# A change to a kernel

A Trainium2 kernel in raw Bass. Each change is traced through the code before it is run; then its result is given, and at the end why.

## The inputs

From the reference program:

~~~python
kernel_name = 'mk_flamingo_gated_d2_seqx_r8_1c8099'
~~~

The reference program's inputs, by name, type and shape:

~~~text
x: float32 [8, 128, 128]
ctx_1024: float32 [8, 128, 128]
mask_BxS2_bf0: bool [8, 128]
g_xattn: float32 [2]
g_ffn: float32 [2]
L0_xattn_Wq: float32 [128, 1024]
L0_xattn_Wk: float32 [128, 1024]
L0_xattn_Wv: float32 [128, 1024]
L0_xattn_Wo: float32 [1024, 128]
L0_xattn_bo: float32 [128]
L0_ffn_gate_w: float32 [12, 128]
L0_ffn_expert_bias: float32 [12]
L0_ffn_w1: float32 [8, 256, 128]
L0_ffn_w2: float32 [8, 128, 256]
L1_xattn_Wq: float32 [128, 128]
L1_xattn_bq: float32 [128]
L1_xattn_Wk: float32 [128, 128]
L1_xattn_bk: float32 [128]
L1_xattn_Wv: float32 [128, 128]
L1_xattn_bv: float32 [128]
L1_xattn_Wo: float32 [128, 128]
L1_xattn_bo: float32 [128]
L1_ffn_router_w: float32 [128, 8]
L1_ffn_router_b: float32 [8]
L1_ffn_routed_w1: float32 [8, 128, 64]
L1_ffn_routed_w3: float32 [8, 128, 64]
L1_ffn_routed_w2: float32 [8, 64, 128]
L1_ffn_shared_w1: float32 [2, 128, 64]
L1_ffn_shared_w3: float32 [2, 128, 64]
L1_ffn_shared_w2: float32 [2, 64, 128]
~~~

## The kernel

This version passes the check below. Parts that the changes do not touch are left out, as marked.

~~~python
import math
from contextlib import ExitStack
import numpy as np
import concourse.bass as bass
from concourse import mybir
F32 = mybir.dt.float32
F32R = mybir.dt.float32r
BF16 = mybir.dt.bfloat16
U8 = mybir.dt.uint8
ALU = mybir.AluOpType
ACT = mybir.ActivationFunctionType
X = mybir.AxisListType.X
P = 128
B = 8
T = B * P
HALF = T // 2
HB = B // 2
# ... lines 18 to 24 left out
E1, E1S = 8, 10
F1 = 64
C1 = E1S * F1 // P
# ... lines 28 to 30 left out
N1 = 2 * C1
MASKED = -float(2 ** 100)
EPS = 1e-5
def pair1(n):
    return (n % C1 - 1) % C1
def ring_order():
    uses = [("k", 0, 0), ("k", 0, 1), ("t", 0, 0), ("v", 0, 0), ("q", 0, 0), ("q", 0, 1), ("v", 0, 1)]
    for u in range(UNITS):
        s = u // 2 + 1
        if s < STEPS:
            uses += ([("k", s, 0), ("q", s, 0), ("k", s, 1)] if u % 2 == 0 else
                     [("q", s, 1), ("v", s, 0), ("v", s, 1)])
        uses += {4: [("t", 0, 1)], 12: [("t", 1, 0)], 13: [("l", 0, 0)], 14: [("k1", 0), ("k1", 1)],
                 15: [("v1", 0), ("v1", 1)]}.get(u, [])
        uses += {8: [("y0", 0, 0)], 9: [("y0", 0, 1)]}.get(u, [])
    for n in range(N0):
        uses += {0: [("y0", 1, 0)], 1: [("y0", 1, 1)], 5: [("t", 1, 1)], 6: [("l", 0, 1)], 10: [("t", 2, 0)],
# ... lines 48 to 59 stand in the diff
    return uses
RING = ring_order()
USE = {name: k for k, name in enumerate(RING)}
AREAS = [("s", 0, 0), ("s", 0, 1)]
for seq in range(B):
    AREAS += [("s", seq + 1, 0), ("s", seq + 1, 1)] if seq + 1 < B else []
    AREAS += [("t", seq, 0), ("t", seq, 1)]
AREA = {name: k for k, name in enumerate(AREAS)}
def build(nc, x, ctxT, mask, g_x, g_f, w0, wo0, bo0, gw0, gb0, f0w1, f0w2,
          wqk1, bqk1, wv1, bv1, wo1, bo1, gw1, gb1, f1w13, f1w2,
          ident, causal, k_rows, zeros, col_sel, pairs, rev0, rev1, out):
    with ExitStack() as ctx:
        def sb(name, shape, dt=F32):
            return ctx.enter_context(nc.sbuf_tensor(name, shape, dt))
        def sem(name):
            return ctx.enter_context(nc.semaphore(name))
        x_sb = sb("x_sb", [P, B, P])
        ctx_f = sb("ctx_f", [P, T])
        mask_u8 = sb("mask_u8", [P, T], U8)
        gates_in = sb("gates_in", [P, 4])
        id_sb = sb("id_sb", [P, P])
# ... lines 81 to 86 left out
        gw_sb = [sb("gw0_sb", [P, E0]), sb("gw1_sb", [P, E1])]
        gb_sb = [sb("gb0_sb", [P, E0]), sb("gb1_sb", [P, E1])]
        rev_sb = [sb("rev0_sb", [P, E0]), sb("rev1_sb", [P, E1])]
        maskb = sb("maskb", [P, B, P], BF16)
# ... lines 91 to 95 left out
        ctxT_lo = sb("ctxT_lo", [P, T], F32R)
        xn = sb("xn", [P, B, P])
        xnT = sb("xnT", [P, HALF])
        xnT_hi = sb("xnT_hi", [P, T], F32R)
        xnT_lo = sb("xnT_lo", [P, T], F32R)
        stats = sb("stats", [P, B, 6])
        mv = sb("mv", [P, B, 2])
        var_eps = sb("var_eps", [P, B])
        neg_half = sb("neg_half", [P, B])
        rstd = sb("rstd", [P, B])
        euler = sb("euler", [P, HB])
# ... lines 107 to 115 left out
        v0 = arena_f[:, 4 * T:6 * T].rearrange("p (s b n) -> p s b n", s=2, b=HB)
        v1pad = arena_f[:, 0:4 * T].rearrange("p (b i n) -> p b i n", b=B, i=4)
# ... lines 118 to 133 left out
        q1_hi = sb("q1_hi", [P, HALF], F32R)
        q1_lo = sb("q1_lo", [P, HALF], F32R)
        v1f = sb("v1f", [P, B, P])
        NM = sb("NM", [P, P])
        R1 = sb("R1", [P, P])
        oT1 = sb("oT1", [P, T])
        logit = sb("logit", [P, HB, E0])
# ... lines 141 to 151 stand in the diff
        f0_w2 = sb("f0_w2", [P, E0F, 2, P])
        f1_r = sb("f1_r", [P, 2, 2 * C1 * P], F32R)
        f1_hi, f1_lo = f1_r[:, 0], f1_r[:, 1]
        k1_hi, k1_lo = f1_r[:, 0, 0:T], f1_r[:, 1, 0:T]
        f1_w2 = sb("f1_w2", [P, C1, P])
# ... lines 157 to 160 left out
        SP, TP, OC, MB = (ctx.enter_context(nc.psum_tensor(n, [P, 2, 512], F32)) for n in ("SP", "TP", "OC", "MB"))
# ... lines 162 to 164 left out
        def seqs(h):
            return slice(HB * h, HB * (h + 1))
        def batch(b):
            return slice(P * b, P * (b + 1))
        def by_seq(ap):
            return ap.rearrange("p (b k) -> p b k", b=HB)
        def nth(n, h):
            return 2 * n + h + 1
        def area(*name):
            return AREA[name] % 3, AREA[name] // 3
        in_x = [sem("in_x0"), sem("in_x1")]
        in_ctx = [sem("in_ctx0"), sem("in_ctx1")]
        in_id, in_mask, in_misc, in_r0, in_f0, in_f0w2, in_wo, in_w1, in_wv1, in_r1, in_f1, in_f1w2 = (
            sem(n) for n in ("in_id", "in_mask", "in_misc", "in_r0", "in_f0", "in_f0w2", "in_wo", "in_w1", "in_wv1",
                             "in_r1", "in_f1", "in_f1w2"))
        in_rows = sem("in_rows")
        in_w0 = [sem("in_w0a"), sem("in_w0b")]
        consts, ctx_hi, ctx_lo, mask_done, tanh_done, bog_done, bqk_done = (
            sem(n) for n in ("consts", "ctx_hi", "ctx_lo", "mask_done", "tanh_done", "bog_done", "bqk_done"))
        w_first = sem("w_first")
        w_hi, w_lo, f0_his, f0_los, f1_his, f1_los, w1_his, w1_los = (
            sem(n) for n in ("w_hi", "w_lo", "f0_his", "f0_los", "f1_his", "f1_los", "w1_his", "w1_los"))
        full = [sem("full0"), sem("full1")]
        logit_in = sem("logit_in")
        q_ready, k_ready, v_ready = sem("q_ready"), sem("k_ready"), sem("v_ready")
        scores, masked, maxed, shifted, turned, expd, o_full, o_sum, o_done = (
            sem(n) for n in ("scores", "masked", "maxed", "shifted", "turned", "expd", "o_full", "o_sum", "o_done"))
        stat, rstds, normed_, hi_, lo_, flat_, biased, res = (
            sem(n) for n in ("stat", "rstd", "xn", "xhi", "xlo", "xflat", "biased", "res"))
        diff, ediff, gated = ([sem(f"{n}{i}") for i in range(2)] for n in ("diff", "ediff", "gated"))
        h_full, hid_done, y_full, added = (sem(n) for n in ("h_full", "hid_done", "y_full", "added"))
        k1_his, k1_los, v1_done, v1_clear, v1_pad, k_moved = (
            sem(n) for n in ("k1_his", "k1_los", "v1_done", "v1_clear", "v1_pad", "k_moved"))
        warm_set = sem("warm_set")
        row_made, row_sent, row_moved = sem("row_made"), sem("row_sent"), sem("row_moved")
        k_sent, q_sent = sem("k_sent"), [sem("q_sent0"), sem("q_sent1")]
        q1_his, q1_los = sem("q1_his"), sem("q1_los")
        q_moved = [sem(f"q_moved{i}") for i in range(4)]
# ... lines 203 to 208 stand in the diff
        order = {e: [sem(f"{e}_order"), 0] for e in ("dve", "pool")}
        def link(eng, name, ins):
            c = order[name]
            c[1] += 1
            ins.then_inc(c[0], 1)
            eng.wait_ge(c[0], c[1])
        def ring(name):
            return MB[:, USE[name] % 2, :]
        def wait_full(eng, name):
# ... lines 218 to 224 stand in the diff
                    "b": (up1, 2 * a + 2)}[kind]
        def area_read(kind, b, j):
            return (maxed1 if kind == "s" else expd1), 2 * b + j + 1
        block = ctx.enter_context(nc.Block())
        @block.sync
        def _(sp):
            def spread(dst, src, n, s):
                sp.dma_start(dst, src.rearrange("(a t) -> a t", a=1).to_broadcast([P, n])).then_inc(s, 16)
            xt = x.rearrange("b t d -> t b d")
            sp.dma_start(x_sb[:, seqs(0), :], xt[:, seqs(0), :]).then_inc(in_x[0], 16)
            sp.dma_start(w0_raw[:, 0], w0[0]).then_inc(in_w0[0], 16)
            sp.dma_start(id_sb[:], ident).then_inc(in_id, 16)
            sp.dma_start(causal_sb[:], causal).then_inc(in_mask, 16)
            spread(mask_u8[:], mask, T, in_mask)
            sp.dma_start(x_sb[:, seqs(1), :], xt[:, seqs(1), :]).then_inc(in_x[1], 16)
            sp.dma_start(ctx_f[:, half(1)], ctxT[:, half(1)]).then_inc(in_ctx[1], 16)
# ... lines 241 to 292 left out
            sp.dma_start(pair_raw, pairs).then_inc(in_pairs, 16)
# ... lines 294 to 310 left out
        def _(pool):
            g = nc.gpsimd
            def const(dst, value):
                g.memset(dst, value).then_inc(consts, 1)
            def rstd_of(n, h):
                pool.wait_ge(stat, nth(n, h))
                if n == h == 0:
                    pool.wait_ge(consts, 1)
                link(pool, "pool", g.tensor_scalar(var_eps[:, seqs(h)], mv[:, seqs(h), 1], EPS, None, ALU.add))
                g.tensor_tensor(rstd[:, seqs(h)], var_eps[:, seqs(h)], neg_half[:, seqs(h)], ALU.pow
                                ).then_inc(rstds, 1)
            def split_w0(gr, part):
                sl = slice(0, 512) if part == 0 else slice(512, 768)
                pool.wait_ge(w_hi, 2 * gr + part + 1)
                g.tensor_tensor(w0_lo[:, gr, sl], w0_raw[:, gr % 2, sl], w0_hi[:, gr, sl].bitcast(F32), ALU.subtract
                                ).then_inc(w_lo, 1)
            def split_f0(piece):
                sl = slice(512 * piece, 512 * (piece + 1))
                pool.wait_ge(f0_his, piece + 1)
                g.tensor_tensor(f0_lo[:, sl], ew_raw[:, sl], f0_hi[:, sl].bitcast(F32), ALU.subtract
                                ).then_inc(f0_los, 1)
            def split_f1(piece):
                sl = slice(320 * piece, 320 * (piece + 1))
                pool.wait_ge(f1_his, piece + 1)
                g.tensor_tensor(f1_lo[:, sl], ew_raw[:, sl], f1_hi[:, sl].bitcast(F32), ALU.subtract
                                ).then_inc(f1_los, 1)
            def add_bias(n, h):
                pool.wait_ge(normed_, HB * nth(n, h))
                pool.wait_ge(bog_done, 2)
                g.tensor_tensor(x_sb[:, seqs(h), :], x_sb[:, seqs(h), :],
                                bog[:, n // 2].unsqueeze(1).to_broadcast([P, HB, P]), ALU.add).then_inc(biased, 1)
            def shift(u, b):
                pool.wait_ge(maxed, 2 * u + b + 1)
                g.tensor_tensor(S_sb[:, b], S_sb[:, b], nmax[:, b].unsqueeze(2).to_broadcast([P, H4, P]), ALU.add
                                ).then_inc(shifted, 1)
            def best_difference(n, h):
                pool.wait_ge(diff[n], h + 1)
# ... lines 348 to 353 stand in the diff
            const(row_of[:], 0.0)
            const(NM[:], 0.0)
            pool.wait_ge(consts, 4)
            for b in range(2):
# ... lines 358 to 360 left out
            hooks = {0: [lambda: split_w0(2, 0), lambda: split_w0(2, 1)],
# ... lines 362 to 365 left out
            for u in range(UNITS):
                shift(u, 0)
                shift(u, 1)
                for hook in hooks.get(u, ()):
# ... lines 370 to 375 left out
            hooks = {0: [lambda: add_bias(2, 1)], 2: [lambda: split_f1(0), lambda: split_f1(1)],
                     3: [lambda: split_f1(2), lambda: split_f1(3)], 7: [lambda: rstd_of(3, 0)]}
            for b in range(B):
                for hook in hooks.get(b, ()):
# ... lines 380 to 384 left out
        def _(act):
            sc = nc.scalar
            def split_ctx(h):
                act.wait_ge(in_ctx[h], 16)
                sc.activation(ctxT_hi[:, half(h)], ctx_f[:, half(h)], ACT.Copy).then_inc(ctx_hi, 1)
            def split_w0(gr, part):
                sl = slice(0, 512) if part == 0 else slice(512, 768)
                act.wait_ge(in_w0[gr % 2], 16 * (gr // 2 + 1))
                sc.activation(w0_hi[:, gr, sl], w0_raw[:, gr % 2, sl], ACT.Copy).then_inc(w_hi, 1)
            def split_f0(piece):
                sl = slice(512 * piece, 512 * (piece + 1))
                act.wait_ge(in_f0, 16)
                sc.activation(f0_hi[:, sl], ew_raw[:, sl], ACT.Copy).then_inc(f0_his, 1)
            def split_f1(piece):
# ... lines 399 to 402 left out
                sc.activation(f1_hi[:, sl], ew_raw[:, sl], ACT.Copy).then_inc(f1_his, 1)
# ... lines 404 to 408 left out
            def xnT_hi_copy(n, h):
                name = ("t", n, h)
                wait_full(act, name)
                sc.activation(xnT_hi[:, half(h)], ring(name), ACT.Copy).then_inc(hi_, 1)
# ... lines 413 to 434 left out
            def exp0(u, b):
# ... lines 436 to 438 left out
                sc.activation(PT[:, b], TP[:, b, :].rearrange("p (h q) -> p h q", h=H4), ACT.Exp).then_inc(expd, 1)
            def keys1(h):
# ... lines 441 to 444 left out
                sc.activation(k1_hi[:, half(h)], ring(name), ACT.Identity, bias=bqk[:, 1:2]).then_inc(k1_his, 1)
            def key_rows():
                act.wait_ge(in_rows, 16)
                act.wait_ge(row_made, 1)
                sc.activation(k1_hi, k1_lo.bitcast(F32), ACT.Identity, bias=k_rows_sb[:, 0:1]).then_inc(row_made, 1)
            def queries1(h):
# ... lines 451 to 454 left out
                sc.activation(q1_hi[:], ring(name), ACT.Identity, bias=bqk[:, 0:1]).then_inc(q1_his, 1)
            def values1(h, i):
                act.wait_ge(v1_done, h + 1)
                act.wait_ge(v1_clear, 16)
                heads = slice(HB * h, HB * (h + 1)), slice(None), slice(DH1 * i, DH1 * (i + 1))
                sc.activation(v1pad[:, :, i].rearrange("p b (j d) -> p b j d", j=4)[:, *heads],
                              v1f[:].rearrange("p b (j d) -> p b j d", j=4)[:, *heads], ACT.Copy).then_inc(v1_pad, 1)
            def silu0(n, c):
# ... lines 463 to 465 left out
                bank = (SP, TP)[n % 2]
                sc.activation(hid[:, n % 2, c, :], bank[:, c, :], ACT.Silu).then_inc(hid_done, 1)
            def exp1(b, j):
# ... lines 469 to 474 left out
                ins = sc.activation(PT1[b % 3][:, 2 * j:2 * j + 2], SLOT[slot][:].rearrange("p j (i q) -> p j i q", i=4),
                                    ACT.Exp)
                ins.then_inc(expd1, 1)
            def silu_1(n):
# ... lines 479 to 481 left out
                bank = (OC, SP)[n % 2]
                sc.activation(hid[:, n % 2, 0, :], bank[:, 0, :], ACT.Silu).then_inc(silu1, 1)
            def gates_hi(h):
                name = ("g", h)
                wait_full(act, name)
                if h:
# ... lines 488 to 494 stand in the diff
            act.dma_start(ctx_f[:, half(0)], ctxT[:, half(0)]).then_inc(in_ctx[0], 16)
            split_w0(0, 0)
            split_ctx(0)
            split_w0(0, 1)
            keys0(0, 0)
            keys0(0, 1)
            xnT_hi_copy(0, 0)
# ... lines 502 to 509 left out
            sc.activation(tanh_g[:], gates_in[:], ACT.Tanh).then_inc(tanh_done, 1)
            hooks = {0: [lambda: split_w0(2, 0), lambda: split_w0(2, 1)], 2: [lambda: split_w0(3, 0), lambda: split_w0(3, 1)],
                     4: [lambda: xnT_hi_copy(0, 1)], 5: [key_rows],
                     6: [lambda: split_f0(0)], 7: [lambda: split_f0(1)], 8: [lambda: split_f0(2)],
                     9: [lambda: split_f0(3)], 10: [lambda: split_w1(0), lambda: split_w1(1)],
                     12: [lambda: xnT_hi_copy(1, 0)], 14: [lambda: keys1(0), lambda: keys1(1)]}
            for u in range(UNITS):
# ... lines 517 to 526 left out
                for hook in hooks.get(u, ()):
# ... lines 528 to 530 left out
            hooks = {5: [lambda: xnT_hi_copy(1, 1)],
                     6: [lambda: values1(0, 0), lambda: values1(0, 1)], 7: [lambda: values1(0, 2), lambda: values1(0, 3)],
                     8: [lambda: values1(1, 0), lambda: values1(1, 1)], 9: [lambda: values1(1, 2), lambda: values1(1, 3)], 10: [lambda: xnT_hi_copy(2, 0)], 11: [lambda: queries1(0)]}
            for n in range(N0):
                silu0(n, 0)
                silu0(n, 1)
                for hook in hooks.get(n, ()):
                    hook()
            hooks = {0: [lambda: xnT_hi_copy(2, 1)], 1: [lambda: queries1(1)],
                     2: [lambda: split_f1(0), lambda: split_f1(1)], 3: [lambda: split_f1(2), lambda: split_f1(3)],
                     4: [pair_rows]}
            for b in range(B):
                for hook in hooks.get(b, ()):
                    hook()
# ... lines 545 to 551 stand in the diff
                    hook()
        @block.vector
        def _(dve):
            v = nc.vector
            def statistics(n, h):
                if n == 0:
                    dve.wait_ge(in_x[h], 16)
                for b in range(HB * h, HB * (h + 1)):
                    ins = v.bn_stats(stats[:, b, :], x_sb[:, b, :])
                link(dve, "dve", ins)
                for b in range(HB * h, HB * (h + 1)):
                    ins = v.bn_aggr(mv[:, b, :], stats[:, b, :])
                ins.then_inc(stat, 1)
            def normed(n, h):
                dve.wait_ge(rstds, nth(n, h))
                dve.wait_ge(stat, nth(n, h))
                for b in range(HB * h, HB * (h + 1)):
                    v.scalar_tensor_tensor(xn[:, b, :], x_sb[:, b, :], mv[:, b, 0:1], rstd[:, b:b + 1].to_broadcast([P, P]),
# ... lines 570 to 580 stand in the diff
                                ).then_inc(ctx_lo, 1)
            def split_w0(part):
                sl = slice(0, 512) if part == 0 else slice(512, 768)
                dve.wait_ge(w_hi, part + 1)
                v.tensor_tensor(w0_lo[:, 0, sl], w0_raw[:, 0, sl], w0_hi[:, 0, sl].bitcast(F32), ALU.subtract
                                ).then_inc(w_first, 1)
            def make_mask(h):
                dve.wait_ge(in_mask, 32)
                v.scalar_tensor_tensor(maskb[:, seqs(h), :], by_seq(mask_u8[:, half(h)]), MASKED,
                                       causal_sb[:].unsqueeze(1).to_broadcast([P, HB, P]), ALU.mult, ALU.min
# ... lines 591 to 595 left out
            def add_mask(u, b):
# ... lines 597 to 601 left out
                v.tensor_tensor(S_sb[:, b].rearrange("p (r a) k -> p r a k", r=2),
                                SP[:, :, 2 * P * b:2 * P * (b + 1)].rearrange("p r (a k) -> p r a k", a=2),
                                maskb[:, HB * h + 2 * w + b, :].unsqueeze(1).unsqueeze(1).to_broadcast([P, 2, 2, P]), ALU.add
# ... lines 605 to 610 left out
            def normalise(u):
# ... lines 612 to 619 left out
                v.transpose(R[:].rearrange("p (m r) -> p m r", r=32),
                            rsumT[:].rearrange("p b c -> p (b c)").unsqueeze(2).to_broadcast([P, 8, 32])).then_inc(o_sum, 1)
# ... lines 622 to 624 left out
                v.tensor_tensor(oT[:, 2 * g:2 * g + 2, 2 * P * w:2 * P * (w + 1)],
                                OC[:, 0, :].rearrange("p (a q) -> p a q", a=2),
                                R[:].unsqueeze(1).to_broadcast([P, 2, 2 * P]), ALU.mult).then_inc(o_done, 1)
            def residual(n, h, w):
                name = ("y0" if n == 0 else "y1", h, w)
                b = HB * h + 2 * w
                wait_full(dve, name)
                dve.wait_ge(biased, nth(n, h))
                ins = v.scalar_tensor_tensor(x_sb[:, b:b + 2, :], ring(name)[:, 0:2 * P].rearrange("p (b d) -> p b d", b=2),
                                             tanh_g[:, n:n + 1], x_sb[:, b:b + 2, :], ALU.mult, ALU.add)
                ins.then_inc(res, 1)
            def stats_after(n, h):
                dve.wait_ge(res, 2 * nth(n // 2, h))
                statistics(n, h)
            def route_best(n, h, parts=(0, 1)):
                ne = E0 if n == 0 else E1
                t_ = lambda k: rt[:, k, :, 0:ne]
                wide = lambda ap: ap.unsqueeze(2).to_broadcast([P, HB, ne])
                over = lambda r: r[:].unsqueeze(1).to_broadcast([P, HB, ne])
                L = logit[:, :, 0:ne]
                def first_best(src, best, onehot):
                    link(dve, "dve", v.tensor_reduce(rs[:, best, :], src, X, ALU.max))
                    link(dve, "dve", v.tensor_tensor(t_(2), src, wide(rs[:, best, :]), ALU.is_equal))
                    link(dve, "dve", v.tensor_tensor(t_(2), t_(2), over(rev_sb[n]), ALU.mult))
                    link(dve, "dve", v.tensor_reduce(rs[:, 7, :], t_(2), X, ALU.max))
                    link(dve, "dve", v.tensor_tensor(t_(onehot), t_(2), wide(rs[:, 7, :]), ALU.is_equal))
                if 0 in parts:
# ... lines 652 to 655 left out
                    v.tensor_tensor(L, ring(name)[:, 0:HB * ne].rearrange("p (b e) -> p b e", e=ne), over(gb_sb[n]), ALU.add
                                    ).then_inc(logit_in, 1)
                    dve.wait_ge(logit_in, nth(n, h))
                    first_best(L, 0, 0)
                if 1 in parts:
                    link(dve, "dve", v.scalar_tensor_tensor(t_(3), t_(0), -3.0e38, L, ALU.mult, ALU.add))
                    first_best(t_(3), 1, 1)
                    v.tensor_tensor(rs[:, 2, :], rs[:, 1, :], rs[:, 0, :], ALU.subtract).then_inc(diff[n], 1)
            def route_gates(n, h):
# ... lines 665 to 671 stand in the diff
                if n == 0:
                    link(dve, "dve", v.tensor_scalar(rs[:, 5, :], rs[:, 5, :], tanh_g[:, 2:3], None, ALU.mult))
                link(dve, "dve", v.tensor_tensor(rs[:, 6, :], rs[:, 5, :], rs[:, 3, :], ALU.mult))
                v.tensor_tensor(t_(4), t_(0), wide(rs[:, 5, :]), ALU.mult)
# ... lines 676 to 682 stand in the diff
                    for b in range(HB * h, HB * (h + 1)):
                        ins = v.scalar_tensor_tensor(x_sb[:, b, :], xn[:, b, :], wzero[:, b:b + 1], x_sb[:, b, :],
                                                     ALU.mult, ALU.add)
                    link(dve, "dve", ins)
            def expert0(n):
# ... lines 688 to 691 left out
                for t in range(HB):
                    b = HB * h + t
                    ins = v.scalar_tensor_tensor(x_sb[:, b, :], OC[:, n % 2, batch(t)], gate0[:, b, e:e + 1], x_sb[:, b, :],
                                                 ALU.mult, ALU.add)
# ... lines 696 to 703 left out
            def split_w1(j):
                sl = slice(P * j, P * (j + 1))
                dve.wait_ge(w1_his, j + 1)
                v.scalar_tensor_tensor(w1_lo[:, sl], w1_raw[:, sl], SCALE1 if j == 0 else 1.0, w1_hi[:, sl].bitcast(F32),
                                       ALU.mult, ALU.subtract).then_inc(w1_los, 1)
            def keys1(h):
                name = ("k1", h)
                dve.wait_ge(k1_his, h + 1)
                ins = v.scalar_tensor_tensor(k1_lo[:, half(h)], ring(name), bqk[:, 1:2], k1_hi[:, half(h)].bitcast(F32),
                                             ALU.add, ALU.subtract)
                ins.then_inc(k1_los, 1)
            def queries1(h):
                name = ("q1", h)
                dve.wait_ge(q1_his, h + 1)
                ins = v.scalar_tensor_tensor(q1_lo[:], ring(name), bqk[:, 0:1], q1_hi[:].bitcast(F32),
                                             ALU.add, ALU.subtract)
                ins.then_inc(q1_los, 1)
            def values1(h):
# ... lines 722 to 724 left out
                ins = v.tensor_tensor(v1f[:, seqs(h), :], by_seq(ring(name)),
                                      bv1_sb[:].unsqueeze(1).to_broadcast([P, HB, P]), ALU.add)
# ... lines 727 to 733 left out
            def shift1(b):
# ... lines 735 to 738 left out
                v.tensor_tensor(q1s[:, :, batch(b)], q1s[:, :, batch(b)].bitcast(F32),
                                ring(name)[:, 0:P].unsqueeze(1).to_broadcast([P, 4, P]), ALU.add).then_inc(shifted1, 1)
            def normalise1(b):
# ... lines 742 to 745 left out
                v.reciprocal(R1[:], ring(name)[:, P:2 * P]).then_inc(o_sum1, 1)
                dve.wait_ge(o_sum1, b + 1)
                ins = v.tensor_tensor(oT1[:, batch(b)], ring(name)[:, 0:P], R1[:], ALU.mult)
                ins.then_inc(o_done1, 1)
            def hidden1(n):
                h, c = n // C1, pair1(n)
                dve.wait_ge(silu1, n + 1)
                if n > 1:
                    dve.wait_ge(y1_full, n - 1)
                bank = (OC, SP)[n % 2]
                ins = v.tensor_tensor(hid[:, n % 2, 1, :], hid[:, n % 2, 0, :], bank[:, 1, :], ALU.mult)
                if c == C1 - 1:
                    ins.then_inc(up1, 2)
                else:
                    ins.then_inc(up1, 1)
                    wait_full(dve, ("b", n))
                    dve.wait_ge(up1, 2 * n + 1)
# ... lines 763 to 769 stand in the diff
                dve.wait_ge(y1_full, C1 * (h + 1))
                v.scalar_tensor_tensor(xn[:, b:b + 2, :], TP[:, h, 2 * P * w:2 * P * (w + 1)].rearrange("p (b d) -> p b d", b=2),
                                       tanh_g[:, 3:4], x_sb[:, b:b + 2, :], ALU.mult, ALU.add).then_inc(fin, 1)
            statistics(0, 0)
            split_w0(0)
            split_ctx(0)
            normed(0, 0)
            split_w0(1)
            xnT_lo_copy(0, 0)
            make_mask(0)
            hooks = {1: [lambda: split_ctx(1)], 2: [lambda: statistics(0, 1), output_bias], 3: [lambda: normed(0, 1)],
                     4: [lambda: xnT_lo_copy(0, 1)], 5: [lambda: make_mask(1)],
                     10: [lambda: stats_after(1, 0), bias_qk],
                     11: [lambda: split_w1(0), lambda: split_w1(1), lambda: normed(1, 0)],
                     12: [lambda: xnT_lo_copy(1, 0)], 13: [lambda: route_best(0, 0, (0,))],
                     14: [lambda: route_best(0, 0, (1,)), lambda: keys1(0), lambda: keys1(1)],
                     15: [lambda: values1(0), lambda: values1(1), lambda: route_gates(0, 0)]}
            for u in range(UNITS):
                if u in (9, 10):
                    residual(0, 0, u - 9)
# ... lines 790 to 795 left out
                for hook in hooks.get(u, ()):
                    hook()
            normalise(UNITS - 1)
            hooks = {0: [lambda: residual(0, 1, 0)], 1: [lambda: residual(0, 1, 1), lambda: stats_after(1, 1)],
                     3: [lambda: normed(1, 1)], 4: [lambda: xnT_lo_copy(1, 1)],
                     5: [lambda: route_best(0, 1, (0,))], 6: [lambda: route_best(0, 1, (1,))],
                     7: [lambda: stats_of_sum(0), lambda: route_gates(0, 1)], 8: [lambda: normed(2, 0)],
                     9: [lambda: xnT_lo_copy(2, 0)], 10: [lambda: queries1(0)]}
            for n in range(N0):
                expert0(n)
                for hook in hooks.get(n, ()):
                    hook()
            stats_of_sum(1)
            dve.wait_ge(consts, 6)
            max1(0, 0)
# ... lines 811 to 818 stand in the diff
                    hook()
                if b + 1 < B:
                    max1(b + 1, 0)
                    max1(b + 1, 1)
                for hook in mid.get(b, ()):
# ... lines 824 to 826 left out
                for hook in late.get(b, ()):
                    hook()
            normalise1(B - 2)
            xnT_lo_copy(3, 0)
            normalise1(B - 1)
# ... lines 832 to 840 stand in the diff
                hidden1(n)
                for hook in hooks.get(n, ()):
                    hook()
            finish(1, 0)
            finish(1, 1)
        @block.tensor
        def _(pe):
            mm = nc.tensor.matmul
# ... lines 849 to 856 left out
            def done(name, ins):
                ins.then_inc(full[USE[name] % 2], 1)
            def three(out_, w, m, start=True, stop=True):
                mm(out_, w[0], m[0], start=True, stop=False)
                mm(out_, w[0], m[1], start=False, stop=False)
                return mm(out_, w[1], m[0], start=False, stop=True)
            def keep_clock(dst, times):
                for _ in range(times):
                    ins = mm(dst, warm_sb[:, 0:P], warm_sb[:, 0:dst.shape[-1]], start=True, stop=True)
                return ins
            def fill_wait(b):
                name = ("w", b)
                done(name, keep_clock(take(name)[:, 0:256], 16))
            def xn_transposes(n, h):
                name = ("t", n, h)
                bank = take(name)
                pe.wait_ge(normed_, HB * nth(n, h))
                if n == h == 0:
                    pe.wait_ge(in_id, 16)
                for b in range(HB):
                    ins = nc.tensor.transpose(bank[:, batch(b)], xn[:, HB * h + b, :], id_sb[:])
                done(name, ins)
# ... lines 879 to 883 left out
            def keys0(s, p):
                h, g = s // G, s % G
                name = ("k", s, p)
                bank = take(name)
# ... lines 888 to 892 left out
            def queries0(s, p):
                h, g = s // G, s % G
                name = ("q", s, p)
                bank = take(name)
                if g == 0:
                    pe.wait_ge(lo_, nth(0, h))
                c = slice(P * p, P * (p + 1))
                done(name, three(bank, (w0_hi[:, g, c], w0_lo[:, g, c]), (xnT_hi[:, half(h)], xnT_lo[:, half(h)])))
            def values0(s, w):
                h, g = s // G, s % G
                name = ("v", s, w)
                bank = take(name)
# ... lines 905 to 950 left out
            def output0(h, w):
                name = ("y0", h, w)
                bank = take(name)
# ... lines 954 to 959 left out
            def logits(n, h):
                name = ("l", n, h)
                bank = take(name)
                ne = E0 if n == 0 else E1
                pe.wait_ge(flat_, nth(n, h))
# ... lines 965 to 968 left out
            def hidden0(n):
                h, e = n // E0F, n % E0F
                if n == 0:
                    pe.wait_ge(f0_los, 4)
                    pe.wait_ge(masked, 2 * UNITS)
                    pe.wait_ge(lo_, nth(1, 0))
# ... lines 975 to 978 left out
                if n == E0F:
                    pe.wait_ge(lo_, nth(1, 1))
# ... lines 981 to 997 left out
            def keys1(h):
                name = ("k1", h)
                bank = take(name)
                pe.wait_ge(w1_los, 2)
                done(name, three(bank, (w1_hi[:, P:2 * P], w1_lo[:, P:2 * P]), (ctxT_hi[:, half(h)], ctxT_lo[:, half(h)])))
            def values1(h):
                name = ("v1", h)
                bank = take(name)
# ... lines 1006 to 1009 left out
            def queries1(h):
                name = ("q1", h)
                bank = take(name)
                pe.wait_ge(lo_, nth(2, h))
# ... lines 1014 to 1035 left out
            def turned1(b, j):
                slot = slot_for("t", b, j)
                pe.wait_ge(shifted1, b + 1)
                for i in range(4):
                    for r in range(2):
                        rows = slice(32 * (2 * j + r), 32 * (2 * j + r + 1))
                        ins = mm(SLOT[slot][:, r, batch(i)], k1s[rows, i, batch(b)], q1s[rows, i, batch(b)],
                                 start=True, stop=True)
                ins.then_inc(slot_full[slot], 1)
            def maxima1(b):
                name = ("m", b)
                bank = take(name)
# ... lines 1048 to 1051 left out
            def outputs1(b):
                bank = take(("o", b))
                pe.wait_ge(expd1, 2 * (b + 1))
                pe.wait_ge(v1_pad, 4 * (b // HB + 1))
                for i in range(4):
                    for j in range(4):
                        rows = slice(32 * j, 32 * (j + 1))
                        mm(bank[rows, 0:P], v1pad[:, b, i, rows], PT1[b % 3][:, j, i, :], start=(i == 0), stop=(i == 3))
                for i in range(4):
                    for j in range(4):
                        rows = slice(32 * j, 32 * (j + 1))
                        ins = mm(bank[rows, P:2 * P], col_sel_sb[:, i, rows], PT1[b % 3][:, j, i, :],
                                 start=(i == 0), stop=(i == 3))
                done(("o", b), ins)
            def output1(h, w):
                name = ("y1", h, w)
                bank = take(name)
                pe.wait_ge(o_done1, HB * h + 2 * w + 2)
                for b in range(2):
                    ins = mm(bank[:, batch(b)], oT1[:, batch(HB * h + 2 * w + b)], wo1_sb[:], start=True, stop=True)
                done(name, ins)
            def hidden1(n):
                h, c = n // C1, pair1(n)
                if n == 0:
                    pe.wait_ge(f1_los, 4)
                    pe.wait_ge(lo_, nth(3, 0))
                    pe.wait_ge(*area_read("t", B - 2, 1))
                elif n == 1:
                    pe.wait_ge(*area_read("t", B - 1, 0))
                elif n > 1:
                    pe.wait_ge(up1, 2 * (n - 1))
                    if n == C1:
                        pe.wait_ge(lo_, nth(3, 1))
                for k in range(2):
                    o = slice(2 * P * c + P * k, 2 * P * c + P * (k + 1))
                    ins = three((OC, SP)[n % 2][:, k, :], (f1_hi[:, o], f1_lo[:, o]), (xnT_hi[:, half(h)], xnT_lo[:, half(h)]))
                ins.then_inc(h1_full, 1)
            def expert1(n):
                h, c = n // C1, pair1(n)
                first, last = n % C1 == 0, n % C1 == C1 - 1
                pe.wait_ge(up1, 2 * (n + 1))
                if n == 0:
                    pe.wait_ge(in_f1w2, 16)
                    pe.wait_ge(*area_read("t", B - 1, 1))
                for t in range(HB):
                    ins = mm(TP[:, h, batch(t)], hid[:, n % 2, 1, batch(t)], f1_w2[:, c, :],
                             start=(first and t == 0), stop=last, skip_group_check=True)
                ins.then_inc(y1_full, 1)
            def gates_turn(h):
# ... lines 1101 to 1110 stand in the diff
                bank = take(name)
# ... lines 1112 to 1119 stand in the diff
            keys0(0, 1)
            xn_transposes(0, 0)
            values0(0, 0)
            queries0(0, 0)
            queries0(0, 1)
            values0(0, 1)
            hooks = {4: [lambda: xn_transposes(0, 1)], 12: [lambda: xn_transposes(1, 0)], 13: [lambda: logits(0, 0)],
                     14: [lambda: keys1(0), lambda: keys1(1)], 15: [lambda: values1(0), lambda: values1(1)]}
            pe.wait_ge(consts, 6)
            for u in range(UNITS + 1):
# ... lines 1130 to 1149 left out
                for hook in hooks.get(u, ()):
# ... lines 1151 to 1159 left out
            hooks = {0: [lambda: output0(1, 0)], 1: [lambda: output0(1, 1)], 5: [lambda: xn_transposes(1, 1)],
                     6: [lambda: logits(0, 1)], 10: [lambda: xn_transposes(2, 0)], 11: [lambda: queries1(0)]}
            for n in range(N0):
                for hook in hooks.get(n, ()):
                    hook()
                if n + 1 < N0:
# ... lines 1166 to 1172 stand in the diff
            for b in range(B):
                maxima1(b)
                if b + 1 < B:
                    if b:
                        scores1(b + 1, 0)
# ... lines 1178 to 1183 stand in the diff
                    fill_wait(b)
                turned1(b, 0)
                turned1(b, 1)
                if b == 0:
                    queries1(1)
            outputs1(B - 2)
            xn_transposes(3, 0)
# ... lines 1191 to 1203 stand in the diff
                    logits(1, 1)
                if n + 1 < N1:
                    hidden1(n + 1)
                if n == 4:
                    gates_turn(1)
                expert1(n)
def kernel(**inp):
    import numpy as np
    import concourse.bacc as bacc
    from concourse.bass_utils import run_bass_kernel_spmd as run
    a = {k: np.asarray(v) for k, v in inp.items()}
    t = np.ascontiguousarray
    w0 = np.stack([a[f"L0_xattn_W{n}"].reshape(P, G, 256) for n in "qkv"], 2).reshape(P, G, 768).transpose(1, 0, 2)
    wo0 = a["L0_xattn_Wo"].reshape(G, H4, 2, 32, P).transpose(0, 2, 1, 3, 4).reshape(8, P, P)
    f1 = lambda n: (np.concatenate([a[f"L1_ffn_routed_{n}"], a[f"L1_ffn_shared_{n}"]])
                    .reshape(C1, 2, P, F1).transpose(0, 2, 1, 3).reshape(C1, P, P))
    w2 = np.concatenate([a["L1_ffn_routed_w2"], a["L1_ffn_shared_w2"]]).reshape(C1, P, P)
# ... lines 1221 to 1227 stand in the diff
        "g_x": a["g_xattn"], "g_f": a["g_ffn"],
        "w0": t(w0), "wo0": t(wo0), "bo0": a["L0_xattn_bo"],
        "gw0": t(a["L0_ffn_gate_w"].T), "gb0": a["L0_ffn_expert_bias"],
        "f0w1": t(a["L0_ffn_w1"].transpose(0, 2, 1)),
        "f0w2": t(a["L0_ffn_w2"].reshape(E0F, P, 2, P).transpose(0, 3, 2, 1).reshape(E0F, P, 2 * P)),
        "wqk1": t(np.concatenate([a["L1_xattn_Wq"].T, a["L1_xattn_Wk"].T], 1)),
        "bqk1": t(np.stack([a["L1_xattn_bq"], a["L1_xattn_bk"]], 1)),
# ... lines 1235 to 1237 left out
        "f1w13": t(np.concatenate([f1("w1"), f1("w3")], 2)), "f1w2": w2,
        "ident": np.eye(P, dtype=np.float32),
        "causal": np.where(row[None, :] > row[:, None], MASKED, 0.0).astype(np.float32),
        "k_rows": k_rows, "zeros": np.zeros(4 * T, np.float32), "col_sel": col_sel, "pairs": pairs,
        "rev0": np.arange(E0, 0, -1).astype(np.float32), "rev1": np.arange(E1, 0, -1).astype(np.float32),
# ... lines 1243 to 1246 left out
    out = nc.dram_tensor("out_x", (B, P, P), F32, kind="ExternalOutput").ap()
# ... lines 1248 to 1250 left out
~~~

## The check

Each version is built for the chip and then run in the instruction-level simulator with its race detector on. The run must end, and the outputs must be finite and agree with the reference within bounds. A version can fail by a data race, a semaphore race, a deadlock, NaN or inf, wrong values, a read of memory that it has not written, or a refusal by the build. The simulator fills memory that was never written with NaN and refuses most reads of bytes that still belong to an earlier tile.

## Change 1, to the kernel above

~~~diff
--- before.py
+++ after.py
@@ -48,12 +48,12 @@
                  11: [("q1", 0)]}.get(n, [])
     for b in range(B):
         uses.append(("m", b))
-        uses += {0: [("t", 2, 1)], 6: [("y1", 0, 0), ("y1", 0, 1)]}.get(b, [])
+        uses += {0: [("t", 2, 1)], 7: [("y1", 0, 0), ("y1", 0, 1)]}.get(b, [])
         uses.append(("o", b - 2) if b > 1 else ("w", b))
         uses += [("q1", 1)] if b == 0 else []
     uses += [("o", B - 2), ("t", 3, 0), ("o", B - 1), ("l", 1, 0)]
-    uses += [("y1", 1, 0), ("y1", 1, 1), ("g", 0), ("t", 3, 1)]
-    for n in range(1, N1):
+    uses += [("y1", 1, 0), ("y1", 1, 1), ("g", 0), ("b", 1), ("t", 3, 1)]
+    for n in range(2, N1):
         if pair1(n) < C1 - 1:
             uses.append(("b", n))
         uses += {2: [("l", 1, 1)], 4: [("g", 1)]}.get(n, [])
@@ -141,11 +141,11 @@
         rt = sb("rt", [P, 6, HB, E0])
         rs = sb("rs", [P, 8, HB])
         gate0 = sb("gate0", [P, B, E0])
-        gate1 = sb("gate1", [P, HB, E1])
+        gate1 = sb("gate1", [P, HB, 2, 32])
         wzero = sb("wzero", [P, B])
-        gateT_hi, gateT_lo = q1_hi[0:E1, :], q1_lo[0:E1, :]
-        pair_raw = ctx_f[0:E1, 0:(C1 - 1) * P].rearrange("p (c n) -> p c n", n=P)
-        pair_sel = ctxT_lo[0:E1, 0:(C1 - 1) * P].rearrange("p (c n) -> p c n", n=P)
+        gateT = q1_hi
+        pair_raw = ctx_f[:, 0:(C1 - 1) * P].rearrange("p (c n) -> p c n", n=P)
+        pair_sel = ctxT_lo[:, 0:(C1 - 1) * P].rearrange("p (c n) -> p c n", n=P)
         ew_raw = sb("ew_raw", [P, 2 * E0F * P])
         f0_hi = sb("f0_hi", [P, 2 * E0F * P], F32R)
         f0_lo = sb("f0_lo", [P, 2 * E0F * P], F32R)
@@ -203,6 +203,7 @@
         slot_full = [sem(f"slot_full{i}") for i in range(3)]
         maxed1, shifted1, expd1, o_sum1, o_done1 = (
             sem(n) for n in ("maxed1", "shifted1", "expd1", "o_sum1", "o_done1"))
+        gate_clear = sem("gate_clear")
         gate_hi, gate_lo, pairs_done, in_pairs = sem("gate_hi"), sem("gate_lo"), sem("pairs_done"), sem("in_pairs")
         h1_full, silu1, up1, y1_full = (sem(n) for n in ("h1_full", "silu1", "up1", "y1_full"))
         fin, stored = sem("fin"), sem("stored")
@@ -218,7 +219,7 @@
             eng.wait_ge(full[USE[name] % 2], USE[name] // 2 + 1)
         def ring_read(kind, a, b=0):
             return {"k": (k_ready, 2 * a + b + 1), "q": (q_ready, 2 * a + b + 1), "v": (v_ready, 2 * a + b + 1),
-                    "t": (flat_, nth(a // 2, b)) if a % 2 else (lo_, nth(a, b)), "l": (logit_in, nth(a, b)),
+                    "t": (lo_, nth(a, b)), "l": (logit_in, nth(a, b)),
                     "y0": (res, 2 * a + b + 1), "y1": (res, 4 + 2 * a + b + 1),
                     "k1": (k1_los, a + 1), "v1": (v1_done, a + 1), "q1": (q1_los, a + 1),
                     "m": (shifted1, a + 1), "o": (o_done1, a + 1), "g": (gate_lo, a + 1),
@@ -348,6 +349,7 @@
                 g.tensor_tensor(rs[:, 3, :], euler[:], rs[:, 2, :], ALU.pow).then_inc(ediff[n], 1)
             g.memset(warm_sb[:], 0.0).then_inc(warm_set, 1)
             const(neg_half[:], -0.5)
+            g.memset(gate1[:], 0.0).then_inc(gate_clear, 1)
             g.memset(k1_lo.bitcast(F32), 0.0).then_inc(row_made, 1)
             rstd_of(0, 0)
             const(euler[:], math.e)
@@ -488,7 +490,7 @@
                     act.wait_ge(up1, 2 * C1)
                 else:
                     act.wait_ge(q_sent[1], 48)
-                sc.activation(gateT_hi, ring(name)[0:E1, :], ACT.Copy).then_inc(gate_hi, 1)
+                sc.activation(gateT[0:64, :], ring(name)[0:64, :], ACT.Copy).then_inc(gate_hi, 1)
             def pair_rows():
                 act.wait_ge(in_pairs, 16)
                 sc.activation(pair_sel, pair_raw, ACT.Copy).then_inc(pairs_done, 1)
@@ -545,7 +547,7 @@
                 exp1(b, 0)
                 exp1(b, 1)
             xnT_hi_copy(3, 0)
-            hooks = {1: [lambda: gates_hi(0), lambda: xnT_hi_copy(3, 1)], 5: [lambda: gates_hi(1)]}
+            hooks = {1: [lambda: gates_hi(0)], 2: [lambda: xnT_hi_copy(3, 1)], 5: [lambda: gates_hi(1)]}
             for n in range(N1):
                 silu_1(n)
                 for hook in hooks.get(n, ()):
@@ -570,11 +572,12 @@
                                            ALU.subtract, ALU.mult).then_inc(normed_, 1)
             def xnT_lo_copy(n, h):
                 name = ("t", n, h)
+                if n % 2:
+                    wait_full(dve, name)
+                    v.tensor_copy(xnT[:], ring(name)).then_inc(flat_, 1)
                 dve.wait_ge(hi_, nth(n, h))
                 ins = v.tensor_tensor(xnT_lo[:, half(h)], ring(name), xnT_hi[:, half(h)].bitcast(F32), ALU.subtract)
                 ins.then_inc(lo_, 1)
-                if n % 2:
-                    v.tensor_copy(xnT[:], ring(name)).then_inc(flat_, 1)
             def split_ctx(h):
                 dve.wait_ge(ctx_hi, h + 1)
                 v.tensor_tensor(ctxT_lo[:, half(h)], ctx_f[:, half(h)], ctxT_hi[:, half(h)].bitcast(F32), ALU.subtract
@@ -665,7 +668,6 @@
                 ne = E0 if n == 0 else E1
                 t_ = lambda k: rt[:, k, :, 0:ne]
                 wide = lambda ap: ap.unsqueeze(2).to_broadcast([P, HB, ne])
-                dst = gate0[:, seqs(h), :] if n == 0 else gate1[:]
                 dve.wait_ge(ediff[n], h + 1)
                 link(dve, "dve", v.tensor_scalar(rs[:, 4, :], rs[:, 3, :], 1.0, None, ALU.add))
                 link(dve, "dve", v.reciprocal(rs[:, 5, :], rs[:, 4, :]))
@@ -676,7 +678,13 @@
                 link(dve, "dve", v.tensor_tensor(t_(5), t_(1), wide(rs[:, 6, :]), ALU.mult))
                 if n == 1 and h == 1:
                     wait_full(dve, ("g", 0))
-                v.tensor_tensor(dst, t_(4), t_(5), ALU.add).then_inc(gated[n], 1)
+                if n == 0:
+                    v.tensor_tensor(gate0[:, seqs(h), :], t_(4), t_(5), ALU.add).then_inc(gated[n], 1)
+                else:
+                    if h == 0:
+                        dve.wait_ge(gate_clear, 1)
+                    twice = [t_(k).unsqueeze(2).to_broadcast([P, HB, 2, ne]) for k in (4, 5)]
+                    v.tensor_tensor(gate1[:, :, :, 0:ne], *twice, ALU.add).then_inc(gated[n], 1)
                 if n == 0:
                     dve.wait_ge(gated[0], h + 1)
                     link(dve, "dve", v.tensor_reduce(wzero[:, seqs(h)], gate0[:, seqs(h), E0F:E0], X, ALU.add))
@@ -763,7 +771,7 @@
                     v.tensor_tensor(hid[:, n % 2, 1, :], hid[:, n % 2, 1, :], ring(("b", n)), ALU.mult).then_inc(up1, 1)
             def gates_lo(h):
                 dve.wait_ge(gate_hi, h + 1)
-                v.tensor_tensor(gateT_lo, ring(("g", h))[0:E1, :], gateT_hi.bitcast(F32), ALU.subtract
+                v.tensor_tensor(gateT[32:64, :], ring(("g", h))[32:64, :], gateT[32:64, :].bitcast(F32), ALU.subtract
                                 ).then_inc(gate_lo, 1)
             def finish(h, w):
                 b = HB * h + 2 * w
@@ -811,8 +819,9 @@
             max1(0, 1)
             normed(2, 1)
             early = {1: [lambda: queries1(1)]}
-            mid = {0: [lambda: xnT_lo_copy(2, 1)], 6: [lambda: residual(1, 0, 0), lambda: residual(1, 0, 1)]}
-            late = {6: [lambda: stats_after(3, 0)], 7: [lambda: normed(3, 0)]}
+            mid = {0: [lambda: xnT_lo_copy(2, 1)], 7: [lambda: residual(1, 0, 0), lambda: residual(1, 0, 1),
+                                                       lambda: stats_after(3, 0)]}
+            late = {7: [lambda: normed(3, 0)]}
             for b in range(B):
                 shift1(b)
                 for hook in early.get(b, ()):
@@ -832,9 +841,7 @@
             route_best(1, 0)
             residual(1, 1, 0)
             residual(1, 1, 1)
-            stats_after(3, 1)
-            route_gates(1, 0)
-            hooks = {0: [lambda: normed(3, 1), lambda: gates_lo(0)], 1: [lambda: xnT_lo_copy(3, 1)],
+            hooks = {0: [lambda: route_gates(1, 0), lambda: stats_after(3, 1), lambda: gates_lo(0), lambda: normed(3, 1)], 1: [lambda: xnT_lo_copy(3, 1)],
                      2: [lambda: route_best(1, 1)], 3: [lambda: route_gates(1, 1)], 4: [lambda: gates_lo(1)],
                      5: [lambda: finish(0, 0), lambda: finish(0, 1)]}
             for n in range(N1):
@@ -1101,10 +1108,10 @@
                 name = ("g", h)
                 bank = take(name)
                 if h == 0:
-                    keep_clock(bank[:, 256:512], 20)
+                    keep_clock(bank[:, 256:512], 10)
                 pe.wait_ge(gated[1], h + 1)
                 for b in range(HB):
-                    ins = nc.tensor.transpose(bank[0:E1, batch(b)], gate1[:, b, :], id_sb[:])
+                    ins = nc.tensor.transpose(bank[0:64, batch(b)], gate1[:, b].rearrange("p g e -> p (g e)"), id_sb[:])
                 done(name, ins)
             def spread_gates(n):
                 name = ("b", n)
@@ -1112,8 +1119,7 @@
                 pe.wait_ge(pairs_done, 1)
                 pe.wait_ge(gate_lo, n // C1 + 1)
                 c = pair1(n)
-                mm(bank, pair_sel[:, c, :], gateT_hi, start=True, stop=False)
-                done(name, mm(bank, pair_sel[:, c, :], gateT_lo, start=False, stop=True))
+                done(name, mm(bank, pair_sel[:, c, :], gateT[:], start=True, stop=True))
             pe.wait_ge(warm_set, 1)
             keep_clock(SP[:, 0, :], 20)
             keys0(0, 0)
@@ -1166,7 +1172,7 @@
                     hidden0(n + 1)
                 expert0(n)
             hooks = {0: [lambda: xn_transposes(2, 1)],
-                     6: [lambda: output1(0, 0), lambda: output1(0, 1)]}
+                     7: [lambda: output1(0, 0), lambda: output1(0, 1)]}
             scores1(0, 0)
             scores1(0, 1)
             scores1(1, 0)
@@ -1178,6 +1184,11 @@
                     scores1(b + 1, 1)
                 for hook in hooks.get(b, ()):
                     hook()
+                if b == B - 1:
+                    turned1(b, 0)
+                    turned1(b, 1)
+                    outputs1(b - 2)
+                    break
                 if b > 1:
                     outputs1(b - 2)
                 else:
@@ -1191,13 +1202,16 @@
             outputs1(B - 1)
             logits(1, 0)
             hidden1(0)
-            hidden1(1)
             output1(1, 0)
             output1(1, 1)
+            hidden1(1)
+            expert1(0)
             gates_turn(0)
-            expert1(0)
+            hidden1(2)
+            spread_gates(1)
             xn_transposes(3, 1)
-            for n in range(1, N1):
+            expert1(1)
+            for n in range(2, N1):
                 if pair1(n) < C1 - 1:
                     spread_gates(n)
                 if n == 2:
@@ -1221,7 +1235,8 @@
     row = np.arange(P)
     k_rows = (row % 8 == row // 8 % 4).astype(np.float32)[:, None]
     col_sel = (row[None, :] // DH1 % 4 == np.arange(4)[:, None]).astype(np.float32).reshape(4 * P)
-    pairs = (row[None, None, :] // F1 + 2 * np.arange(C1 - 1)[None, :, None] == np.arange(E1)[:, None, None]).astype(np.float32)
+    pairs = np.where(row[:, None, None] < 64, row[None, None, :] // F1 + 2 * np.arange(C1 - 1)[None, :, None]
+                     == row[:, None, None] % 32, False).astype(np.float32)
     arrays = {
         "x": a["x"], "ctxT": t(a["ctx_1024"].transpose(2, 0, 1).reshape(P, T)),
         "mask": t(a["mask_BxS2_bf0"]).reshape(T),
~~~

### Trace

1. Hunks in order.
   - `ring_order`: `y1,0,*` moves from b=6 to b=7; `("b", 1)` goes before `("t", 3, 1)`; the last loop starts at 2.
   - Buffers: `gate1` becomes [P,4,2,32]; `gateT` is all of `q1_hi`; `pair_raw` and `pair_sel` span 128 rows.
   - New semaphore `gate_clear`. `ring_read("t")` always gives `lo_`.
   - Pool: memset of `gate1`.
   - ACT: `gates_hi` copies 64 rows; `xnT_hi_copy(3,1)` moves to n=2.
   - DVE: the flat copy goes before the `hi_` wait; `gate1` is written twice over; `gates_lo` works on rows 32:64; residual and statistics hooks move; `route_gates(1,0)` enters hook 0.
   - PE: 64-row gate transposes; one spread matmul; the b=7 order changes; the tail is reordered.
   - Host: `pairs` becomes [128,4,128].

2. Does PE issue in RING order? C1 = 10*64/128 = 5 and N1 = 10.
   - The RING from m7 is m7, y00, y01, o5, o6, t30, o7, l10, y10, y11, g0, b1, t31, b2, l11, b3, b4, g1, b6 to b9.
   - PE at b=7 does `maxima1(7)`, both `output1(0,·)`, `turned1(7,·)` (not in the ring), `outputs1(5)`, then `break`.
   - It goes on with o6, t30, o7, l10, `hidden1(0)`, y10, y11, `hidden1(1)`, `expert1(0)`, g0, `hidden1(2)`, b1, t31, `expert1(1)`, then the loop from n=2. The two orders agree, and `done` counts follow `USE`.

3. Can b=7 deadlock?
   - y00 follows o4's reader, `normalise1(4)` (o_done1 5). The call is among left-out lines; in the visible tail `normalise1(B-2)` follows the loop, so the loop supplies up to 5.
   - y01 needs shifted1 8, from `shift1(7)`, which precedes the residuals.
   - AREAS has 32 entries. t7,0 is index 30 on slot 0, after index 27 (s7,1). t7,1 is index 31 on slot 1, after index 28 (t6,0, expd1 13).
   - Neither needs o5, so moving `turned1(7,·)` ahead of `outputs1(5)` makes no cycle from the printed waits. PT1[1] for b=7 was read last by `outputs1(4)`, issued at b=6.
   - o5 needs res 5 and o6 needs res 6, both from mid hook 7. `stats_after(3,0)` waits 2*nth(1,0) = 6, already supplied. t30 needs o_done1 6, from after o5. No cycle.

4. Can the tail deadlock?
   - DVE runs `route_best(1,0)`, two residuals, `hidden1(0)`, `route_gates(1,0)`, `stats_after(3,1)`, `gates_lo(0)`, `normed(3,1)`.
   - y10 follows o7 (o_done1 8) and y11 follows l10 (logit_in 3); both are met before the residuals wait.
   - `hidden1(0)` has c=4 and gives up1=2, so `expert1(0)` proceeds. g0 follows y10 (res 7).
   - ACT does silu 0, silu 1, `gates_hi(0)`. PE issued `hidden1(1)` before `gates_turn(0)`, so silu 1 is not held by the gates.
   - b1 follows y11 (res 8) and needs gate_lo 1. `hidden1(1)` on DVE then brings up1 to 3 and 4.
   - t31 follows g0 (gate_lo 1) and needs normed_ 32, which comes before DVE's `hidden1(1)`.
   - ACT silu 2 needs `hidden1(2)`, whose PE wait is up1 2; then `xnT_hi_copy(3,1)` frees the DVE's `hi_` wait.

5. Does the Pool order fit `route_gates(1,0)` now preceding `stats_after(3,1)`? It needs `ediff[1]` 1 before DVE supplies stat 8. If Pool ran `rstd_of(3,1)` before `best_difference(1,0)`, each would wait on the other. The Pool's tail, lines 380 to 384, is left out. DVE produced diff before stat 8 in the earlier version too, so the reverse order has no support in a printed line. This remains open and carries no verdict.

6. The later trips.
   - b2 follows b1 (up1 4); l11 follows t31 (lo_ 8); b3 follows b2 (up1 6); b4 follows l11 (logit_in 4, hook 2).
   - g1 follows b3 (up1 8); `gates_turn(1)` needs gated 2 from hook 3. b6 follows b4 (up1 10) and b7 follows g1 (gate_lo 2).
   - ACT `gates_hi(1)` runs after silu 5, and `hidden1(5)` precedes `gates_turn(1)` on PE. All are satisfiable.

7. Are the gate values right?
   - `gate1` holds 8 gates at columns 0:8 and 32:40 of each 64, with zeros from Pool elsewhere. `dve.wait_ge(gate_clear, 1)` orders the memset before the write, and `gated` orders both before PE.
   - The transpose fills bank rows 0:64. ACT writes hi to all 64 rows; DVE replaces rows 32:64 by PSUM minus hi, element for element in place.
   - `pairs` has ones only where row%32 equals 2c plus 0 or 1, at most 7, and row < 64. The product is hi + lo.
   - Rows 64:128 are stale q1 values times zero. ACT `queries1(1)` wrote them finite, and DVE waited `q1_his` 2 before `gate_lo`.

8. Overwriting `q1_hi`.
   - For h=0, `act.wait_ge(q_sent[1], 48)` stands before the write; the DMAs it counts are left out, yet a rewrite of this buffer already used rows of every head.
   - For h=1, `up1` 10 means DVE consumed b4, so PE finished with the h=0 gates. The route_gates h=1 write waits for g0 full.
   - Widening `pair_raw` and `pair_sel` keeps the same columns; the waits before the `pair_raw` DMA are not printed.

9. Operand legality.
   - Rows 32:64 begin on a quadrant in output, PSUM and SBUF inputs, with only one PSUM input. The gate add uses [P,4,2,8] patterns, the same rank as `add_mask`.
   - Matmul output 512 fp32 is one bank. `gate1` grows by 896 bytes per partition; the total cannot be formed.

10. Moving the flat copy: does `lo_` cover it? DVE reads the bank for `xnT`, then for `xnT_lo`. The Trainium skill (VectorE queue) gives strict FIFO, and `lo_` comes from the later read. Rewriting `xnT` is safe because `route_best(1,0)` waited for l10 before `xnT_lo_copy(3,1)`.

11. Does the earlier flat copy collide with ACT? `v.tensor_copy(xnT[:], ring(name))` and `sc.activation(xnT_hi[:, half(h)], ring(name), ACT.Copy)` now both wait only for full of the same bank. Nothing orders these two reads. The Trainium skill (PSUM) says that ScalarE and VectorE reading one bank and quadrant together raise a collision on the chip, so this is a real hardware hazard for t10, t11, t30 and t31. The bytes are only read, so no ordinary data race exists. A checker that counts read pairs as bank conflicts would refuse it; one that needs a write would not.

12. Weighing. The ring, the gate arithmetic and the reorderings close on printed waits. Two matters stay open: the Pool tail order, and the unordered reads of step 11. The second is the riskiest new access; a conflict with no writer leaves the simulated values intact, and `lo_` closes the bank's reuse. The likelier forecast is a pass, with a bank conflict as the main alternative.

Verdict before the run: it passes the check (chance of passing: 62 in 100).

### Result

The version failed with a data race.

~~~text
PsumBankConflict: PSUM bank conflict (core 0): Activation READ(MB) and the earlier DVE READ(MB) both use PSUM bank 7, partitions 0-31, and nothing orders them: the earlier instruction is DVE instruction #153 and engine Activation is only synchronized with DVE instructions through #146.
Prior Instruction I-1178 : DVE TensorCopy wait:S[full1]>=25 out=[dt.float32@xnT_set:[[512, 128], [1, 512]]] in=[dt.float32@MB_set+512:[[1024, 128], [1, 512]]]  update:S[xflat]++1
Current Instruction I-545 : ACT Activation wait:S[full1]>=25 out=[dt.float32r@xnT_hi_set:[[1024, 128], [1, 512]]] in=[dt.float32@MB_set+512:[[1024, 128], [1, 512]], 0, 1, 0] func=ActivationFunctionType.Copy  update:S[xhi]++1
~~~

## Trying a fix

Step 11 found this: the DVE `TensorCopy` into `xnT` and the ACT copy into `xnT_hi` read bank 7 of `MB` for t10, both behind only `full1` 25. Moving the `hi_` wait above the flat copy orders every odd n, without making ACT wait for DVE.

~~~diff
--- before.py
+++ after.py
@@ -573,8 +573,8 @@
             def xnT_lo_copy(n, h):
                 name = ("t", n, h)
+                dve.wait_ge(hi_, nth(n, h))
                 if n % 2:
                     wait_full(dve, name)
                     v.tensor_copy(xnT[:], ring(name)).then_inc(flat_, 1)
-                dve.wait_ge(hi_, nth(n, h))
                 ins = v.tensor_tensor(xnT_lo[:, half(h)], ring(name), xnT_hi[:, half(h)].bitcast(F32), ALU.subtract)
                 ins.then_inc(lo_, 1)
~~~

ACT finishes its read before `hi_` rises, so both DVE reads follow it. The flat copy still precedes the subtraction, and `lo_` still closes the bank. DVE already waited for `hi_` in this function, and ACT's copy of a tile does not wait for that tile's flat copy or logits, so no new cycle arises. The reported fault lies at t10, before the rearranged tail: the left-out Pool order around `best_difference(1, 0)` and the left-out DMA waits on `q1_hi` remain untested. A pass is likelier. Chance of passing: 73 in 100.

The patched version passed the check.

The run confirms that ordering the two reads removes the conflict, and that the rearranged tail and the left-out waits hold in the simulator; the patched version was not run on a chip. The patch cures the fault. It gives up the overlap of the flat copy with ACT's read, and the kept `wait_full(dve, name)` is redundant behind `hi_`. Making ACT wait on `flat_` for odd n is another, untested place.

## Why change 1 failed

The Trainium skill's PSUM page decides the case: two engines on one bank and quadrant must be ordered, reads against reads included. Before the change `dve.wait_ge(hi_, nth(n, h))` stood ahead of both DVE reads, and ACT increments `hi_` on completing its own. On the chip, overlapping reads would raise the collision error and mostly return wrong data, by the same page.

The trace in hindsight. Step 11 found the exact pair and the right tiles, then step 12 set it aside. Step 11 split on whether a checker counts read pairs, though the PSUM page that it cited includes them; the message shows that this checker does.

Step 12 also rested on "a conflict with no writer leaves the simulated values intact". Values do not matter to a check on order, and on the chip colliding readers mostly get wrong data. Its ranking of a pass above a certain unordered pair was therefore wrong. Its claim that the reorderings "close on printed waits" with two matters open was also too strong: step 3 rested on a left-out `normalise1` call, step 8 on left-out DMAs and waits, and step 9 could not form the memory total.

Step 5 left the order of Pool's tail open. The patched version has the same lines there and ran to its end in the simulator, so no deadlock arose. Step 8 said that a rewrite of `q1_hi` "already used rows of every head", but the old `gateT_hi` was `q1_hi[0:E1, :]`, eight rows, and no printed line shows that they belong to every head; the patched version keeps the wider write and passes.

To carry over. When a PSUM read is moved ahead of a wait on another engine, check whether that wait was what ordered the two engines on the bank, and count two reads of one bank and quadrant by different engines as a conflict unless something orders them.
